# A change to a kernel

A Trainium2 kernel in Tile for eight cores. Each change is traced through the code before it is run; then its result is given, and at the end why.

## The inputs

From the reference program:

~~~python
kernel_name = 'mk_xattn_ffn_d1_seqx_r8_ecbbb5'
~~~

The reference program's inputs, by name, type and shape, before any split over the cores:

~~~text
x: bfloat16 [64, 128, 128]
ctx_768: bfloat16 [64, 77, 96]
L0_xattn_Wq: bfloat16 [128, 1024]
L0_xattn_Wk: bfloat16 [96, 1024]
L0_xattn_Wv: bfloat16 [96, 1024]
L0_xattn_Wo: bfloat16 [1024, 128]
L0_xattn_bo: bfloat16 [128]
L0_ffn_w_gate: bfloat16 [512, 128]
L0_ffn_w_up: bfloat16 [512, 128]
L0_ffn_w_down: bfloat16 [128, 512]
~~~

## The kernel

This version passes the check below.

~~~python
import concourse.bass as bass
import concourse.replica_groups as rg
from concourse import mybir
from concourse.masks import make_identity
BF = mybir.dt.bfloat16
F16 = mybir.dt.float16
F32 = mybir.dt.float32
I32 = mybir.dt.int32
ALU = mybir.AluOpType
ACTF = mybir.ActivationFunctionType
AX = mybir.AxisListType
ET = mybir.EngineType
ALL = ("core_a", "core_b", "hbm")
G = 4
NK = 77
LIMIT = 1e25
RND = 1536.0
def input_shard_spec():
    return {"x": (ALL, None, None), "ctx_768": (ALL, None, None)}
def peer(arm, logical):
    node = arm.node_id_4
    dst = rg.logical_to_physical_core_id(logical % 128, node)
    a = rg.CoreAddress.from_physical(dst)
    return a.pnc, a.rid, rg.get_dma_mask_from_physical(arm.pa.phys, dst)
def arrivals(arm):
    base, node = arm.logical - arm.logical % 8, arm.node_id_4
    me = rg.logical_to_physical_core_id(base % 128, node)
    return sum(
        rg.get_dma_mask_from_physical(rg.logical_to_physical_core_id((base + r) % 128, node), me).bit_count()
        for r in range(1, 8)
    )
def kernel(tc, ins, outs):
    nc = tc.nc
    out = outs[0]
    V, A, P, T, S = nc.vector, nc.scalar, nc.gpsimd, nc.tensor, nc.sync
    from contextlib import ExitStack
    with ExitStack() as es:
        cst = es.enter_context(tc.sbuf_pool(name="cst", bufs=1))
        wk = es.enter_context(tc.sbuf_pool(name="wk", bufs=3))
        ps = es.enter_context(tc.psum_pool(name="ps", bufs=2))
        recv = [cst.tile([128, 7, 256], BF, name=f"recv{g}") for g in range(G)]
        x_sb = cst.tile([128, G, 2, 128], BF, name="x_sb")
        ctx_sb = cst.tile([128, 5, 96], BF, name="ctx_sb")
        wq_sb = cst.tile([128, 1024], BF, name="wq_sb")
        wk_sb = cst.tile([128, 1024], BF, name="wk_sb")
        wv_sb = cst.tile([128, 1024], BF, name="wv_sb")
        wo_sb = cst.tile([128, 8, 128], BF, name="wo_sb")
        bo_sb = cst.tile([128, 128], BF, name="bo_sb")
        wf_sb = cst.tile([128, 3, 512], BF, name="wf_sb")
        x_v = ins["x"].rearrange("(g b) t d -> g (b t) d", g=G).rearrange("g (p j) d -> p g j d", j=2)
        c_v = ins["ctx_768"].rearrange("b k c -> (b k) c")
        S.dma_start(out=x_sb[:, 0:1], in_=x_v[:, 0:1])
        A.dma_start(out=ctx_sb[:, 0:4], in_=c_v[0:512].rearrange("(c p) d -> p c d", p=128))
        A.dma_start(out=ctx_sb[0:104, 4], in_=c_v[512:616])
        S.dma_start(out=wk_sb[0:96], in_=ins["L0_xattn_Wk"][:, :])
        S.dma_start(out=x_sb[:, 1:G], in_=x_v[:, 1:G])
        S.dma_start(out=wq_sb[:], in_=ins["L0_xattn_Wq"][:, :])
        A.dma_start(out=wv_sb[0:96], in_=ins["L0_xattn_Wv"][:, :])
        S.dma_start(out=wo_sb[:], in_=ins["L0_xattn_Wo"].rearrange("(c p) o -> p c o", p=128))
        P.memset(bo_sb[:], 0.0)
        S.dma_start(out=bo_sb[0:1, :], in_=ins["L0_xattn_bo"].rearrange("(o d) -> o d", o=1))
        S.dma_start(out=wf_sb[:, 0], in_=ins["L0_ffn_w_gate"].rearrange("(p c) d -> p (c d)", c=4))
        S.dma_start(out=wf_sb[:, 1], in_=ins["L0_ffn_w_up"].rearrange("(p c) d -> p (c d)", c=4))
        S.dma_start(out=wf_sb[:, 2], in_=ins["L0_ffn_w_down"][:, :])
        idb = cst.tile([128, 128], BF, name="idb")
        make_identity(nc, idb[:])
        idh = cst.tile([128, 128], F16, name="idh")
        one0 = cst.tile([128, 128], BF, name="one0")
        V.memset(one0[:], 1.0)
        onef = cst.tile([128, 128], F32, name="onef")
        P.memset(onef[:], 1.0)
        mhalf = cst.tile([128, G, 2], F32, name="mhalf")
        V.memset(mhalf[:], -0.5)
        wake = cst.tile([128, 1], F32, name="wake")
        A.activation(wake[:], one0[:, 0:1], ACTF.Exp)
        xnT = cst.tile([128, G, 256], BF, name="xnT")
        ctxT = cst.tile([128, 616], BF, name="ctxT")
        V.memset(wk_sb[96:128], 0.0)
        V.memset(wv_sb[96:128], 0.0)
        V.memset(ctxT[96:128], 0.0)
        QT = cst.tile([128, G, 8, 256], BF, name="QT")
        KT = cst.tile([128, G, 8, 154], BF, name="KT")
        VV = cst.tile([128, 8, 16, 66], BF, name="VV")
        V.memset(VV[64:128, 0:2], 0.0)
        ptb = [cst.tile([128, 2, 4, 128], BF, name=f"ptb{i}") for i in range(3)]
        V.memset(ptb[0][64:128], 0.0)
        P.memset(ptb[1][64:128], 0.0)
        P.memset(VV[0:NK, 0:2, :, 64:65], 1.0)
        P.tensor_copy(idh[:], idb[:])
        den = cst.tile([128, 8, 2, 2, 4], F32, name="den")
        x1 = cst.tile([128, G, 2, 128], F32, name="x1")
        wgu = cst.tile([128, 2, 512], BF, name="wgu")
        wd = cst.tile([128, 4, 128], BF, name="wd")
        xo = cst.tile([128, G, 256], BF, name="xo")
        ot = cst.tile([128, G, 8, 2, 2, 64], BF, name="ot")
        mv1 = cst.tile([128, G, 2, 2], F32, name="mv1")
        rs1 = cst.tile([128, G, 2], F32, name="rs1")
        nb1 = cst.tile([128, G, 2], F32, name="nb1")
        def evac(eng, dst, src):
            if eng is A:
                A.copy(dst, src)
            else:
                V.tensor_copy(dst, src)
        def stats(dst, src, nm):
            st = wk.tile([128, 2, 6], F32, name=f"st_{nm}", tag="st")
            for j in range(2):
                V.bn_stats(st[:, j], src[:, j])
            for j in range(2):
                V.bn_aggr(dst[:, j], st[:, j])
        st1 = cst.tile([128, G, 2, 6], F32, name="st1")
        def ln1_stats(g):
            for j in range(2):
                V.bn_stats(st1[:, g, j], x_sb[:, g, j])
            for j in range(2):
                V.bn_aggr(mv1[:, g, j], st1[:, g, j])
        def ln1_rstd(gs):
            V.tensor_scalar(rs1[:, gs], mv1[:, gs, :, 1], 1e-5, None, ALU.add)
            P.tensor_tensor(rs1[:, gs], rs1[:, gs], mhalf[:, gs], ALU.pow)
        def ln1_shift(gs):
            V.scalar_tensor_tensor(nb1[:, gs], mv1[:, gs, :, 0], -1.0, rs1[:, gs], ALU.mult, ALU.mult)
        xns = {}
        def ln1_apply(g, eng):
            xn = wk.tile([128, 2, 128], BF, name=f"xn{g}", tag="xn")
            for j in range(2):
                eng.tensor_scalar(xn[:, j], x_sb[:, g, j], rs1[:, g, j:j + 1], nb1[:, g, j:j + 1], ALU.mult, ALU.add)
            xns[g] = xn
        def ln1_t(g):
            xn = xns.pop(g)
            pt = ps.tile([128, 2, 128], BF, name=f"xt{g}", tag="sm", bufs=3)
            for j in range(2):
                T.transpose(pt[:, j], xn[:, j], idb[:])
            V.tensor_copy(xnT[:, g], pt[:].rearrange("p j t -> p (j t)"))
        def ctx_t():
            pt = ps.tile([96, 616], BF, name="ctxT_ps", tag="sm", bufs=3)
            for c in range(5):
                n = 128 if c < 4 else 104
                T.transpose(pt[:, c * 128:c * 128 + n], ctx_sb[0:n, c], idb[0:n, 0:n])
            A.copy(ctxT[0:96], pt[:])
        def qt(g, c, eng):
            pq = ps.tile([128, 2, 256], F32, name=f"q{g}{c}", tag="sm", bufs=3)
            for i in range(2):
                T.matmul(pq[:, i], wq_sb[:, bass.ts(2 * c + i, 128)], xnT[:, g], start=True, stop=True)
            evac(eng, QT[:, g, 2 * c:2 * c + 2], pq[:])
        def kt(g, c, eng):
            n = 3 if c < 2 else 2
            pk = ps.tile([128, 3, 154], F32, name=f"k{g}{c}", tag="sm", bufs=3)
            for i in range(n):
                T.matmul(pk[:, i], wk_sb[:, bass.ts(3 * c + i, 128)], ctxT[:, g * 154:(g + 1) * 154], start=True, stop=True)
            evac(eng, KT[:, g, 3 * c:3 * c + n], pk[:, 0:n])
        def vv(b, i, eng):
            pv = ps.tile([NK, 512], F32, name=f"v{b}{i}", tag="sm", bufs=3)
            T.matmul(pv[:], ctxT[:, b * NK:(b + 1) * NK], wv_sb[:, bass.ts(i, 512)], start=True, stop=True)
            evac(eng, VV[0:NK, b, 8 * i:8 * i + 8, 0:64], pv[:].rearrange("k (h d) -> k h d", d=64))
        pts, ons, pTs = {}, {}, {}
        sps, oks = {}, {}
        def scores(n):
            b, c = divmod(n, 2)
            g, hb = divmod(b, 2)
            sp = [ps.tile([NK, 4, 128], F32, name=f"s{n}{s}", tag="s", bufs=3) for s in range(2)]
            for i in range(4):
                for s in range(2):
                    pr = 4 * c + i
                    rows = slice(64 * s, 64 * s + 64)
                    T.matmul(
                        sp[s][:, i].rearrange("k (j p) -> k j p", j=2),
                        KT[rows, g, pr, hb * NK:(hb + 1) * NK],
                        QT[rows, g, pr].rearrange("d (j h p) -> d j h p", j=2, h=2)[:, :, hb],
                        start=True, stop=True,
                    )
            sps[n] = sp
        def expo(n, s):
            A.activation(ptb[n % 3][0:NK, s], sps[n][s][:], ACTF.Exp, scale=0.125)
        def heads_mm(n, s):
            b, c = divmod(n, 2)
            pt = ptb[n % 3]
            o = ps.tile([128, 4, 65], F32, name=f"o{n}{s}", tag="o", bufs=2)
            for i in range(4):
                T.matmul(o[:, i], pt[:, s, i], VV[:, b, 2 * (4 * c + i) + s, 0:65], start=True, stop=True)
            V.reciprocal(den[:, b, c, s], o[:, :, 64])
            oks[n, s] = o
        def heads_norm(n, s):
            b, c = divmod(n, 2)
            o = oks.pop((n, s))
            if c == 0 and s == 0:
                ons[b] = wk.tile([128, 2, 4, 2, 64], BF, name=f"on{b}", tag="on")
            V.tensor_tensor(
                ons[b][:, c, :, s], o[:, :, 0:64],
                den[:, b, c, s].unsqueeze(2).to_broadcast([128, 4, 64]), ALU.mult,
            )
            if c == 1 and s == 1:
                g, hb = divmod(b, 2)
                ob = ons.pop(b)
                for j in range(2):
                    S.dma_start_transpose(
                        out=ot[:, g, :, j, hb],
                        in_=ob[64 * j:64 * j + 64].rearrange("p c i s d -> p (c i s d)"),
                    )
        def wo(g):
            y = ps.tile([128, 2, 128], F32, name=f"y{g}", tag="sm", bufs=3)
            for j in range(2):
                for pr in range(8):
                    T.matmul(y[:, j], ot[:, g, pr, j].rearrange("p h t -> p (h t)"), wo_sb[:, pr], start=pr == 0, stop=False)
                T.matmul(y[:, j], one0[:], bo_sb[:], start=False, stop=True)
            V.tensor_tensor(x1[:, g], y[:], x_sb[:, g], ALU.add)
        asum = cst.tile([128, 3], F32, name="asum")
        wm = cst.tile([128, 3], F32, name="wm")
        wr = cst.tile([128, 3], F32, name="wr")
        t1s = []
        def ternary_sum(w):
            V.tensor_reduce(asum[:, w:w + 1], wf_sb[:, w], AX.X, ALU.add, apply_absolute_value=True)
        def ternary_mean():
            msum = ps.tile([128, 3], F32, name="msum", tag="sm", bufs=3)
            T.matmul(msum[:], onef[:], asum[:], start=True, stop=True)
            V.tensor_scalar(wm[:], msum[:], 1.0 / 65536, 1e-5, ALU.mult, ALU.max)
            V.reciprocal(wr[:], wm[:])
            for w in range(3):
                t1 = wk.tile([128, 512], F16, name=f"t1{w}", tag="t1")
                P.tensor_scalar(t1[:], wf_sb[:, w], wr[:, w:w + 1], RND, ALU.mult, ALU.add)
                t1s.append(t1)
        def ternary_clip(w):
            V.tensor_scalar(t1s[w][:], t1s[w][:], RND + 1.0, RND - 1.0, ALU.min, ALU.max)
        def ternary_b(w):
            t1 = t1s[w]
            pw = ps.tile([128, 4, 128], F16, name=f"pw{w}", tag="sm", bufs=3)
            for c in range(4):
                src = t1[:, bass.ts(c, 128)] if w < 2 else t1[:].rearrange("o (p c) -> o c p", c=4)[:, c]
                T.transpose(pw[:, c], src, idh[:])
            dst = wgu[:, w] if w < 2 else wd[:].rearrange("p c o -> p (c o)")
            V.tensor_scalar(dst, pw[:].rearrange("p c o -> p (c o)"), -RND, None, ALU.add)
        hqs, dhs = {}, {}
        mv2 = cst.tile([128, G, 2, 2], F32, name="mv2")
        st2 = cst.tile([128, G, 2, 6], F32, name="st2")
        rs2 = cst.tile([128, G, 2], F32, name="rs2")
        c2 = cst.tile([128, G, 2, 128], F32, name="c2")
        am2 = cst.tile([128, G, 2], F32, name="am2")
        ri2 = cst.tile([128, G, 2], F32, name="ri2")
        f2 = cst.tile([128, G, 2], F32, name="f2")
        dq2 = cst.tile([128, G, 3, 2], F32, name="dq2")
        q2 = cst.tile([128, 8, 128], F16, name="q2")
        def ffn_a(g):
            for j in range(2):
                V.bn_stats(st2[:, g, j], x1[:, g, j])
            for j in range(2):
                V.bn_aggr(mv2[:, g, j], st2[:, g, j])
            V.tensor_scalar(rs2[:, g], mv2[:, g, :, 1], 1e-5, None, ALU.add)
            for j in range(2):
                P.tensor_scalar(c2[:, g, j], x1[:, g, j], -1.0, mv2[:, g, j, 0:1], ALU.mult, ALU.add)
            P.tensor_tensor(rs2[:, g], rs2[:, g], mhalf[:, g], ALU.pow)
        def ffn_b(g):
            V.tensor_reduce(am2[:, g], c2[:, g], AX.X, ALU.max, apply_absolute_value=True)
            V.tensor_tensor(am2[:, g], am2[:, g], rs2[:, g], ALU.mult)
            V.tensor_scalar(am2[:, g], am2[:, g], 1e-5, None, ALU.max)
            V.reciprocal(ri2[:, g], am2[:, g])
            V.scalar_tensor_tensor(f2[:, g], ri2[:, g], -127.0, rs2[:, g], ALU.mult, ALU.mult)
            for w in range(2):
                P.tensor_scalar(dq2[:, g, w], am2[:, g], wm[:, w:w + 1], 1.0 / 127, ALU.mult, ALU.mult)
            P.tensor_scalar(dq2[:, g, 2], ri2[:, g], wr[:, 1:2], 1e-5, ALU.mult, ALU.mult)
        qTs, pus, sgs, hTs = {}, {}, {}, {}
        def quant_x(t):
            g, j = divmod(t, 2)
            P.tensor_scalar(q2[:, t], c2[:, g, j], f2[:, g, j:j + 1], RND, ALU.mult, ALU.add)
        def codes_t(t):
            pq = ps.tile([128, 128], F16, name=f"pq{t}", tag="sm", bufs=3)
            T.transpose(pq[:], q2[:, t], idh[:])
            qT = wk.tile([128, 128], BF, name=f"qT{t}", tag="qT")
            A.activation(qT[:], pq[:], ACTF.Copy, bias=-RND)
            qTs[t] = qT
        def gate_up(t):
            g, j = divmod(t, 2)
            qT = qTs.pop(t)
            pg = ps.tile([128, 512], F32, name=f"pg{t}", tag="s", bufs=3)
            T.matmul(pg[:], qT[:], wgu[:, 0], start=True, stop=True)
            pu = ps.tile([128, 512], F32, name=f"pu{t}", tag="s", bufs=3)
            T.matmul(pu[:], qT[:], wgu[:, 1], start=True, stop=True)
            sg = wk.tile([128, 512], F32, name=f"sg{t}", tag="sg")
            A.activation(sg[:], pg[:], ACTF.Silu, scale=dq2[:, g, 0, j:j + 1])
            pus[t], sgs[t] = pu, sg
        hs, ahs, ths = {}, {}, {}
        def hid_mul(t):
            h = wk.tile([128, 512], F32, name=f"h{t}", tag="h")
            V.tensor_tensor(h[:], sgs.pop(t)[:], pus.pop(t)[:], ALU.mult)
            hs[t] = h
        def hid_max(t):
            ah = wk.tile([128, 1], F32, name=f"ah{t}", tag="ah")
            V.tensor_reduce(ah[:], hs[t][:], AX.X, ALU.max, apply_absolute_value=True)
            ahs[t] = ah
        def hid_floor(t):
            g, j = divmod(t, 2)
            th = wk.tile([128, 1], F32, name=f"th{t}", tag="th")
            V.tensor_scalar(th[:], ahs.pop(t)[:], 1.0 / 127, dq2[:, g, 2, j:j + 1], ALU.mult, ALU.max)
            ths[t] = th
        def hid_q(t):
            g, j = divmod(t, 2)
            th = ths.pop(t)
            fh = wk.tile([128, 1], F32, name=f"fh{t}", tag="fh")
            V.reciprocal(fh[:], th[:])
            hq = wk.tile([128, 512], F16, name=f"hq{t}", tag="hq")
            P.tensor_scalar(hq[:], hs.pop(t)[:], fh[:], RND, ALU.mult, ALU.add)
            dh = wk.tile([128, 1], F32, name=f"dh{t}", tag="dh", bufs=4)
            P.tensor_scalar(dh[:], th[:], dq2[:, g, 1, j:j + 1], wm[:, 2:3], ALU.mult, ALU.mult)
            hqs[t], dhs[t] = hq, dh
        def hidden_t(t):
            hq = hqs.pop(t)
            ph = ps.tile([128, 4, 128], F16, name=f"ph{t}", tag="sm", bufs=3)
            for k in range(4):
                T.transpose(ph[:, k], hq[:, bass.ts(k, 128)], idh[:])
            hT = wk.tile([128, 4, 128], BF, name=f"hT{t}", tag="hTs")
            A.activation(hT[:], ph[:], ACTF.Copy, bias=-RND)
            hTs[t] = hT
        pys = {}
        def down(t):
            hT = hTs.pop(t)
            py = ps.tile([128, 128], F32, name=f"py{t}", tag="o", bufs=2)
            for k in range(4):
                T.matmul(py[:], hT[:, k], wd[:, k], start=k == 0, stop=k == 3)
            pys[t] = py
        def result(t):
            g, j = divmod(t, 2)
            V.scalar_tensor_tensor(xo[:, g, bass.ts(j, 128)], pys.pop(t)[:], dhs.pop(t)[:], x1[:, g, j], ALU.mult, ALU.add)
        gd = cst.tile([128, 2], F32, name="gd")
        gf = cst.tile([1, 2], F32, name="gf")
        gi = cst.tile([1, 1], I32, name="gi")
        def guard():
            V.tensor_reduce(gd[:, 0:1], den[:], AX.XYZW, ALU.max)
            V.tensor_reduce(gd[:, 1:2], den[:], AX.XYZW, ALU.min)
            V.reciprocal(gd[:, 1:2], gd[:, 1:2])
            V.tensor_scalar(gd[:], gd[:], LIMIT, None, ALU.is_le)
            pg = ps.tile([1, 2], F32, name="guard", tag="sm", bufs=3)
            T.matmul(pg[:], onef[:, 0:1], gd[:], start=True, stop=True)
            V.tensor_copy(gf[:], pg[:])
            V.tensor_tensor(gi[:], gf[:, 0:1], gf[:, 1:2], ALU.add)
            return nc.values_load(gi[:], engines=[ET.PE, ET.Activation, ET.DVE, ET.Pool, ET.SP], min_val=0, max_val=256)
        def safe_heads():
            with tc.For_i(0, G) as g:
                with tc.For_i(0, 8) as pr:
                    qz = wk.tile([128, 256], BF, name="qz", tag="qz")
                    V.tensor_copy(qz[:], QT[:, bass.ds(g, 1), bass.ds(pr, 1)].rearrange("d a b t -> d (a b t)"))
                    kz = wk.tile([128, 2, 154], BF, name="kz", tag="kz")
                    V.memset(kz[:], 0.0)
                    for s in range(2):
                        rows = slice(64 * s, 64 * s + 64)
                        V.tensor_copy(kz[rows, s], KT[rows, bass.ds(g, 1), bass.ds(pr, 1)].rearrange("d a b k -> d (a b k)"))
                    for j in range(2):
                        for hb in range(2):
                            nm = f"{j}{hb}"
                            pe = wk.tile([64, 2, NK], BF, name=f"gp{nm}", tag="gp")
                            mx = wk.tile([64, 3, 2], F32, name=f"gm{nm}", tag="gm")
                            for s in range(2):
                                sp = ps.tile([64, NK], F32, name=f"gs{nm}{s}", tag="s", bufs=3)
                                T.matmul(sp[:], qz[:, 128 * j + 64 * hb:128 * j + 64 * hb + 64], kz[:, s, hb * NK:(hb + 1) * NK], start=True, stop=True)
                                V.tensor_reduce(mx[:, 0, s:s + 1], sp[:], AX.X, ALU.max)
                                V.tensor_scalar(mx[:, 0, s:s + 1], mx[:, 0, s:s + 1], -0.125, None, ALU.mult)
                                A.activation(pe[:, s], sp[:], ACTF.Exp, scale=0.125, bias=mx[:, 0, s:s + 1])
                            V.tensor_reduce(mx[:, 1], pe[:], AX.X, ALU.add)
                            V.reciprocal(mx[:, 2], mx[:, 1])
                            pq = ps.tile([NK, 2, 64], BF, name=f"gt{nm}", tag="sm", bufs=3)
                            for s in range(2):
                                T.transpose(pq[:, s], pe[:, s], idb[0:64, 0:64])
                            pt = wk.tile([NK, 2, 64], BF, name=f"gq{nm}", tag="gq")
                            V.tensor_copy(pt[:], pq[:])
                            o = ps.tile([64, 2, 64], F32, name=f"go{nm}", tag="o", bufs=2)
                            for s in range(2):
                                vh = VV[0:NK, bass.ds(2 * g + hb, 1), bass.ds(2 * pr + s, 1), 0:64].rearrange("k a b e -> k (a b e)")
                                T.matmul(o[:, s], pt[:, s], vh, start=True, stop=True)
                            on = wk.tile([64, 2, 64], BF, name=f"gn{nm}", tag="gn")
                            for s in range(2):
                                V.tensor_scalar(on[:, s], o[:, s], mx[:, 2, s:s + 1], None, ALU.mult)
                            po = ps.tile([128, 64], BF, name=f"gr{nm}", tag="sm", bufs=3)
                            T.transpose(po[:], on[:].rearrange("t s e -> t (s e)"), idb[0:64, 0:64])
                            V.tensor_copy(ot[:, bass.ds(g, 1), bass.ds(pr, 1), j, hb].rearrange("d a b t -> d (a b t)"), po[:])
        warm = ps.tile([128, 8, 128], BF, name="warm", tag="sm", bufs=3)
        for i in range(24):
            T.transpose(warm[:, i % 8], idb[:], idb[:])
        es.enter_context(tc.manual_schedule(engines={ET.PE, ET.Activation, ET.DVE, ET.Pool}))
        nop = lambda: None
        ln1_stats(0)
        ln1_rstd(slice(0, 1))
        ln1_stats(1)
        ctx_t()
        kt(0, 0, A)
        kt(0, 1, A)
        kt(0, 2, A)
        ln1_shift(slice(0, 1))
        ln1_apply(0, V)
        ln1_t(0)
        vv(0, 0, A)
        ln1_stats(2)
        qt(0, 0, V)
        qt(0, 1, A)
        scores(0)
        expo(0, 0)
        expo(0, 1)
        ln1_stats(3)
        ln1_rstd(slice(1, G))
        qt(0, 2, V)
        vv(0, 1, A)
        qt(0, 3, V)
        ln1_shift(slice(1, G))
        ln1_apply(1, P)
        P.memset(ptb[2][64:128], 0.0)
        ln1_apply(2, P)
        ln1_apply(3, P)
        for b in range(2, 8):
            P.memset(VV[64:128, b], 0.0)
            P.memset(VV[0:NK, b, :, 64:65], 1.0)
        units = [[] for n in range(16)]
        units[0] = [lambda: vv(1, 0, A), lambda: vv(1, 1, V)]
        for g in range(1, G):
            units[4 * g - 4] += [lambda g=g: (ln1_t(g), kt(g, 0, A))][:1]
            units[4 * g - 3] += [lambda g=g: kt(g, 1, A), lambda g=g: qt(g, 0, V), lambda g=g: qt(g, 1, A)]
            units[4 * g - 2] += [lambda g=g: kt(g, 2, A), lambda g=g: qt(g, 2, V), lambda g=g: qt(g, 3, A)]
            units[4 * g - 1] += [lambda g=g: vv(2 * g, 0, A), lambda g=g: vv(2 * g, 1, V)]
            units[4 * g] += [lambda g=g: vv(2 * g + 1, 0, A), lambda g=g: vv(2 * g + 1, 1, V)]
        fill = [[] for n in range(16)]
        for w in range(3):
            fill[2 + w].append(lambda w=w: ternary_sum(w))
            fill[6 + w].append(lambda w=w: ternary_clip(w))
        units[12] += [lambda: ternary_b(0)]
        units[13] += [nop, lambda: ternary_b(1), nop]
        fill[13] += [lambda: wo(2)]
        units[14] += [lambda: ternary_b(2), nop, nop]
        units[15] += [nop, nop, nop]
        fill[5].append(ternary_mean)
        fill[5].append(lambda: wo(0))
        fill[9].append(lambda: wo(1))
        for g in range(G - 1):
            fill[4 * g + 6].append(lambda g=g: ffn_a(g))
            fill[4 * g + 7].append(lambda g=g: ffn_b(g))
        fill[13] += [lambda: quant_x(0), lambda: quant_x(1)]
        for n in range(16):
            u = units[n] + [nop] * 3
            if n < 15:
                scores(n + 1)
                expo(n + 1, 0)
            u[0]()
            heads_mm(n, 0)
            if n < 15:
                expo(n + 1, 1)
            u[1]()
            heads_norm(n, 0)
            heads_mm(n, 1)
            u[2]()
            for f in u[3:] + fill[n]:
                f()
            heads_norm(n, 1)
        A.activation(wake[:], wake[:], ACTF.Silu)
        quant_x(2)
        quant_x(3)
        ok = guard()
        with tc.If(ok < 256, preferred_fallthrough_block=False):
            safe_heads()
            for g in range(G - 1):
                wo(g)
                ffn_a(g)
                ffn_b(g)
            for t in range(4):
                quant_x(t)
        codes_t(0)
        codes_t(1)
        gate_up(0)
        codes_t(2)
        gate_up(1)
        hid_mul(0)
        o_v = out.rearrange("(r g b) t d -> g r (b t) d", r=8, g=G).rearrange("g r (p j) d -> g p r (j d)", j=2)
        with tc.collective(replica_groups=[list(range(8))], shared_outs=[r[:] for r in recv], sems=G) as cc:
            def send(g):
                for arm in tc.SwitchCoreId([ET.Pool, ET.SP]):
                    rank = arm.logical % 8
                    if rank == 0:
                        S.dma_start(out=o_v[g, :, 0], in_=xo[:, g])
                        cc.wait_entry_barrier(synchronizes=[recv[g][:]])
                        cc.wait_inc(cc.sems[g], arrivals(arm), acquire=[recv[g][:]])
                        S.dma_start(out=o_v[g, :, 1:8], in_=recv[g][:])
                    else:
                        pnc, rid, mask = peer(arm, arm.logical - rank)
                        cc.remote_dma(recv[g][:, rank - 1], xo[:, g], remote_sem=cc.sems[g],
                                      pid=pnc, routing_id=rid, dma_engine_mask=mask)
            for t in range(10):
                if t == 1:
                    wo(3)
                    ffn_a(3)
                if t == 2:
                    ffn_b(3)
                if t < 8:
                    hid_max(t)
                if t + 4 < 8:
                    quant_x(t + 4)
                if t + 3 < 8:
                    codes_t(t + 3)
                if t + 2 < 8:
                    gate_up(t + 2)
                if t >= 2:
                    down(t - 2)
                if t + 1 < 8:
                    hid_mul(t + 1)
                if t < 8:
                    hid_floor(t)
                if t >= 2:
                    result(t - 2)
                if t < 8:
                    hid_q(t)
                if 1 <= t < 9:
                    hidden_t(t - 1)
                if t >= 3 and t % 2:
                    send((t - 3) // 2)
~~~

## The check

Each version is built for the chip and then run in the instruction-level simulator with its race detector on. The run must end, and the outputs must be finite and agree with the reference within bounds. A version can fail by a data race, a semaphore race, a deadlock, NaN or inf, wrong values, a read of memory that it has not written, or a refusal by the build. The simulator fills memory that was never written with NaN and refuses most reads of bytes that still belong to an earlier tile. Tile gives a tile its slot at its first write; tiles of one tag take their slots in the order in which the code first writes them, while other ready work may be reordered; a deadlock over slots is found when the kernel is built.

## Change 1, to the kernel above

~~~diff
--- before.py
+++ after.py
@@ -57,8 +57,7 @@
         S.dma_start(out=wq_sb[:], in_=ins["L0_xattn_Wq"][:, :])
         A.dma_start(out=wv_sb[0:96], in_=ins["L0_xattn_Wv"][:, :])
         S.dma_start(out=wo_sb[:], in_=ins["L0_xattn_Wo"].rearrange("(c p) o -> p c o", p=128))
-        P.memset(bo_sb[:], 0.0)
-        S.dma_start(out=bo_sb[0:1, :], in_=ins["L0_xattn_bo"].rearrange("(o d) -> o d", o=1))
+        S.dma_start(out=bo_sb[:], in_=ins["L0_xattn_bo"].rearrange("(o d) -> o d", o=1).to_broadcast([128, 128]))
         S.dma_start(out=wf_sb[:, 0], in_=ins["L0_ffn_w_gate"].rearrange("(p c) d -> p (c d)", c=4))
         S.dma_start(out=wf_sb[:, 1], in_=ins["L0_ffn_w_up"].rearrange("(p c) d -> p (c d)", c=4))
         S.dma_start(out=wf_sb[:, 2], in_=ins["L0_ffn_w_down"][:, :])
@@ -195,13 +194,18 @@
                         out=ot[:, g, :, j, hb],
                         in_=ob[64 * j:64 * j + 64].rearrange("p c i s d -> p (c i s d)"),
                     )
-        def wo(g):
-            y = ps.tile([128, 2, 128], F32, name=f"y{g}", tag="sm", bufs=3)
-            for j in range(2):
-                for pr in range(8):
-                    T.matmul(y[:, j], ot[:, g, pr, j].rearrange("p h t -> p (h t)"), wo_sb[:, pr], start=pr == 0, stop=False)
-                T.matmul(y[:, j], one0[:], bo_sb[:], start=False, stop=True)
-            V.tensor_tensor(x1[:, g], y[:], x_sb[:, g], ALU.add)
+        xb = cst.tile([128, G, 2, 128], F32, name="xb")
+        def bias(g):
+            for j in range(2):
+                P.tensor_tensor(xb[:, g, j], x_sb[:, g, j], bo_sb[:], ALU.add)
+        ys = {}
+        def wo_mm(g, j):
+            if j == 0:
+                ys[g] = ps.tile([128, 2, 128], F32, name=f"y{g}", tag="sm", bufs=3)
+            for pr in range(8):
+                T.matmul(ys[g][:, j], ot[:, g, pr, j].rearrange("p h t -> p (h t)"), wo_sb[:, pr], start=pr == 0, stop=pr == 7)
+        def wo_add(g):
+            V.tensor_tensor(x1[:, g], ys.pop(g)[:], xb[:, g], ALU.add)
         asum = cst.tile([128, 3], F32, name="asum")
         wm = cst.tile([128, 3], F32, name="wm")
         wr = cst.tile([128, 3], F32, name="wr")
@@ -212,6 +216,7 @@
             msum = ps.tile([128, 3], F32, name="msum", tag="sm", bufs=3)
             T.matmul(msum[:], onef[:], asum[:], start=True, stop=True)
             V.tensor_scalar(wm[:], msum[:], 1.0 / 65536, 1e-5, ALU.mult, ALU.max)
+        def ternary_mean2():
             V.reciprocal(wr[:], wm[:])
             for w in range(3):
                 t1 = wk.tile([128, 512], F16, name=f"t1{w}", tag="t1")
@@ -237,24 +242,33 @@
         f2 = cst.tile([128, G, 2], F32, name="f2")
         dq2 = cst.tile([128, G, 3, 2], F32, name="dq2")
         q2 = cst.tile([128, 8, 128], F16, name="q2")
-        def ffn_a(g):
-            for j in range(2):
-                V.bn_stats(st2[:, g, j], x1[:, g, j])
-            for j in range(2):
-                V.bn_aggr(mv2[:, g, j], st2[:, g, j])
-            V.tensor_scalar(rs2[:, g], mv2[:, g, :, 1], 1e-5, None, ALU.add)
-            for j in range(2):
-                P.tensor_scalar(c2[:, g, j], x1[:, g, j], -1.0, mv2[:, g, j, 0:1], ALU.mult, ALU.add)
-            P.tensor_tensor(rs2[:, g], rs2[:, g], mhalf[:, g], ALU.pow)
-        def ffn_b(g):
-            V.tensor_reduce(am2[:, g], c2[:, g], AX.X, ALU.max, apply_absolute_value=True)
-            V.tensor_tensor(am2[:, g], am2[:, g], rs2[:, g], ALU.mult)
-            V.tensor_scalar(am2[:, g], am2[:, g], 1e-5, None, ALU.max)
-            V.reciprocal(ri2[:, g], am2[:, g])
-            V.scalar_tensor_tensor(f2[:, g], ri2[:, g], -127.0, rs2[:, g], ALU.mult, ALU.mult)
-            for w in range(2):
-                P.tensor_scalar(dq2[:, g, w], am2[:, g], wm[:, w:w + 1], 1.0 / 127, ALU.mult, ALU.mult)
-            P.tensor_scalar(dq2[:, g, 2], ri2[:, g], wr[:, 1:2], 1e-5, ALU.mult, ALU.mult)
+        qT2 = cst.tile([128, 8, 128], BF, name="qT2")
+        def ln2(g):
+            def stat():
+                for j in range(2):
+                    V.bn_stats(st2[:, g, j], x1[:, g, j])
+            def aggr():
+                for j in range(2):
+                    V.bn_aggr(mv2[:, g, j], st2[:, g, j])
+            def eps():
+                V.tensor_scalar(rs2[:, g], mv2[:, g, :, 1], 1e-5, None, ALU.add)
+                for j in range(2):
+                    P.tensor_scalar(c2[:, g, j], x1[:, g, j], -1.0, mv2[:, g, j, 0:1], ALU.mult, ALU.add)
+                P.tensor_tensor(rs2[:, g], rs2[:, g], mhalf[:, g], ALU.pow)
+            def amax():
+                V.tensor_reduce(am2[:, g], c2[:, g], AX.X, ALU.max, apply_absolute_value=True)
+            def scale():
+                V.tensor_tensor(am2[:, g], am2[:, g], rs2[:, g], ALU.mult)
+            def floor():
+                V.tensor_scalar(am2[:, g], am2[:, g], 1e-5, None, ALU.max)
+            def recip():
+                V.reciprocal(ri2[:, g], am2[:, g])
+            def factor():
+                V.scalar_tensor_tensor(f2[:, g], ri2[:, g], -127.0, rs2[:, g], ALU.mult, ALU.mult)
+                for w in range(2):
+                    P.tensor_scalar(dq2[:, g, w], am2[:, g], wm[:, w:w + 1], 1.0 / 127, ALU.mult, ALU.mult)
+                P.tensor_scalar(dq2[:, g, 2], ri2[:, g], wr[:, 1:2], 1e-5, ALU.mult, ALU.mult)
+            return [stat, aggr, eps, amax, scale, floor, recip, factor]
         qTs, pus, sgs, hTs = {}, {}, {}, {}
         def quant_x(t):
             g, j = divmod(t, 2)
@@ -262,16 +276,13 @@
         def codes_t(t):
             pq = ps.tile([128, 128], F16, name=f"pq{t}", tag="sm", bufs=3)
             T.transpose(pq[:], q2[:, t], idh[:])
-            qT = wk.tile([128, 128], BF, name=f"qT{t}", tag="qT")
-            A.activation(qT[:], pq[:], ACTF.Copy, bias=-RND)
-            qTs[t] = qT
+            A.activation(qT2[:, t], pq[:], ACTF.Copy, bias=-RND)
         def gate_up(t):
             g, j = divmod(t, 2)
-            qT = qTs.pop(t)
             pg = ps.tile([128, 512], F32, name=f"pg{t}", tag="s", bufs=3)
-            T.matmul(pg[:], qT[:], wgu[:, 0], start=True, stop=True)
+            T.matmul(pg[:], qT2[:, t], wgu[:, 0], start=True, stop=True)
             pu = ps.tile([128, 512], F32, name=f"pu{t}", tag="s", bufs=3)
-            T.matmul(pu[:], qT[:], wgu[:, 1], start=True, stop=True)
+            T.matmul(pu[:], qT2[:, t], wgu[:, 1], start=True, stop=True)
             sg = wk.tile([128, 512], F32, name=f"sg{t}", tag="sg")
             A.activation(sg[:], pg[:], ACTF.Silu, scale=dq2[:, g, 0, j:j + 1])
             pus[t], sgs[t] = pu, sg
@@ -317,19 +328,22 @@
         def result(t):
             g, j = divmod(t, 2)
             V.scalar_tensor_tensor(xo[:, g, bass.ts(j, 128)], pys.pop(t)[:], dhs.pop(t)[:], x1[:, g, j], ALU.mult, ALU.add)
-        gd = cst.tile([128, 2], F32, name="gd")
-        gf = cst.tile([1, 2], F32, name="gf")
+        gd = cst.tile([128, 4], F32, name="gd")
         gi = cst.tile([1, 1], I32, name="gi")
-        def guard():
-            V.tensor_reduce(gd[:, 0:1], den[:], AX.XYZW, ALU.max)
-            V.tensor_reduce(gd[:, 1:2], den[:], AX.XYZW, ALU.min)
-            V.reciprocal(gd[:, 1:2], gd[:, 1:2])
+        def guard_part(i):
+            part = den[:, 0:7] if i == 0 else den[:, 7:8]
+            V.tensor_reduce(gd[:, i:i + 1], part, AX.XYZW, ALU.max)
+            V.tensor_reduce(gd[:, 2 + i:3 + i], part, AX.XYZW, ALU.min)
+        def guard_flags():
+            V.reciprocal(gd[:, 2:4], gd[:, 2:4])
+        def guard_sum():
             V.tensor_scalar(gd[:], gd[:], LIMIT, None, ALU.is_le)
-            pg = ps.tile([1, 2], F32, name="guard", tag="sm", bufs=3)
-            T.matmul(pg[:], onef[:, 0:1], gd[:], start=True, stop=True)
-            V.tensor_copy(gf[:], pg[:])
-            V.tensor_tensor(gi[:], gf[:, 0:1], gf[:, 1:2], ALU.add)
-            return nc.values_load(gi[:], engines=[ET.PE, ET.Activation, ET.DVE, ET.Pool, ET.SP], min_val=0, max_val=256)
+            pg = ps.tile([1, 1], F32, name="guard", tag="sm", bufs=3)
+            for i in range(4):
+                T.matmul(pg[:], onef[:, 0:1], gd[:, i:i + 1], start=i == 0, stop=i == 3)
+            V.tensor_copy(gi[:], pg[:])
+        def guard_load():
+            return nc.values_load(gi[:], engines=[ET.PE, ET.Activation, ET.DVE, ET.Pool, ET.SP], min_val=0, max_val=512)
         def safe_heads():
             with tc.For_i(0, G) as g:
                 with tc.For_i(0, 8) as pr:
@@ -387,14 +401,14 @@
         ln1_stats(2)
         qt(0, 0, V)
         qt(0, 1, A)
+        qt(0, 2, V)
         scores(0)
         expo(0, 0)
+        qt(0, 3, A)
         expo(0, 1)
         ln1_stats(3)
         ln1_rstd(slice(1, G))
-        qt(0, 2, V)
-        vv(0, 1, A)
-        qt(0, 3, V)
+        vv(0, 1, V)
         ln1_shift(slice(1, G))
         ln1_apply(1, P)
         P.memset(ptb[2][64:128], 0.0)
@@ -403,58 +417,77 @@
         for b in range(2, 8):
             P.memset(VV[64:128, b], 0.0)
             P.memset(VV[0:NK, b, :, 64:65], 1.0)
+            if b % 2:
+                bias(b // 2)
         units = [[] for n in range(16)]
         units[0] = [lambda: vv(1, 0, A), lambda: vv(1, 1, V)]
         for g in range(1, G):
-            units[4 * g - 4] += [lambda g=g: (ln1_t(g), kt(g, 0, A))][:1]
+            units[4 * g - 4] += [lambda g=g: (ln1_t(g), kt(g, 0, A))]
             units[4 * g - 3] += [lambda g=g: kt(g, 1, A), lambda g=g: qt(g, 0, V), lambda g=g: qt(g, 1, A)]
             units[4 * g - 2] += [lambda g=g: kt(g, 2, A), lambda g=g: qt(g, 2, V), lambda g=g: qt(g, 3, A)]
-            units[4 * g - 1] += [lambda g=g: vv(2 * g, 0, A), lambda g=g: vv(2 * g, 1, V)]
+            units[4 * g - 1] += [lambda g=g: vv(2 * g, 0, A), lambda g=g: vv(2 * g, 1, V), nop]
             units[4 * g] += [lambda g=g: vv(2 * g + 1, 0, A), lambda g=g: vv(2 * g + 1, 1, V)]
-        fill = [[] for n in range(16)]
-        for w in range(3):
-            fill[2 + w].append(lambda w=w: ternary_sum(w))
-            fill[6 + w].append(lambda w=w: ternary_clip(w))
         units[12] += [lambda: ternary_b(0)]
         units[13] += [nop, lambda: ternary_b(1), nop]
-        fill[13] += [lambda: wo(2)]
-        units[14] += [lambda: ternary_b(2), nop, nop]
+        units[14] += [nop, lambda: ternary_b(2), nop]
         units[15] += [nop, nop, nop]
-        fill[5].append(ternary_mean)
-        fill[5].append(lambda: wo(0))
-        fill[9].append(lambda: wo(1))
+        later = [(2, lambda: ternary_sum(0)), (3, lambda: ternary_sum(1)), (4, lambda: ternary_sum(2))]
+        bias(0)
         for g in range(G - 1):
-            fill[4 * g + 6].append(lambda g=g: ffn_a(g))
-            fill[4 * g + 7].append(lambda g=g: ffn_b(g))
-        fill[13] += [lambda: quant_x(0), lambda: quant_x(1)]
+            later += [(4 * g + 5, lambda g=g: wo_mm(g, 0)), (4 * g + 5, lambda g=g: wo_mm(g, 1)), (4 * g + 6, lambda g=g: wo_add(g))]
+            if g == 0:
+                later += [(6, ternary_mean), (6, ternary_mean2)]
+            later += [(4 * g + 6, f) for f in ln2(g)]
+            if g == 1:
+                later += [(11, lambda w=w: ternary_clip(w)) for w in range(3)]
+            if g == 1:
+                later += [(12, lambda: quant_x(0)), (12, lambda: quant_x(1)), (13, lambda: quant_x(2)), (13, lambda: quant_x(3))]
+        def slot(n):
+            if later and later[0][0] <= n:
+                later.pop(0)[1]()
         for n in range(16):
-            u = units[n] + [nop] * 3
+            u = units[n]
             if n < 15:
                 scores(n + 1)
                 expo(n + 1, 0)
             u[0]()
             heads_mm(n, 0)
+            slot(n)
             if n < 15:
                 expo(n + 1, 1)
             u[1]()
             heads_norm(n, 0)
+            slot(n)
             heads_mm(n, 1)
+            slot(n)
             u[2]()
-            for f in u[3:] + fill[n]:
-                f()
+            if n == 15:
+                guard_part(1)
+                slot(n)
+                guard_flags()
+                slot(n)
+                slot(n)
+                guard_sum()
             heads_norm(n, 1)
+            if n == 14:
+                guard_part(0)
+            slot(n)
+        while later:
+            slot(15)
         A.activation(wake[:], wake[:], ACTF.Silu)
-        quant_x(2)
-        quant_x(3)
-        ok = guard()
-        with tc.If(ok < 256, preferred_fallthrough_block=False):
+        ok = guard_load()
+        with tc.If(ok < 512, preferred_fallthrough_block=False):
             safe_heads()
             for g in range(G - 1):
-                wo(g)
-                ffn_a(g)
-                ffn_b(g)
+                wo_mm(g, 0)
+                wo_mm(g, 1)
+                wo_add(g)
+                for f in ln2(g):
+                    f()
             for t in range(4):
                 quant_x(t)
+            A.activation(wake[:], wake[:], ACTF.Silu)
+        A.activation(wake[:], wake[:], ACTF.Silu)
         codes_t(0)
         codes_t(1)
         gate_up(0)
@@ -476,13 +509,18 @@
                         cc.remote_dma(recv[g][:, rank - 1], xo[:, g], remote_sem=cc.sems[g],
                                       pid=pnc, routing_id=rid, dma_engine_mask=mask)
             for t in range(10):
-                if t == 1:
-                    wo(3)
-                    ffn_a(3)
+                if t == 0:
+                    wo_mm(3, 0)
+                    wo_mm(3, 1)
+                    wo_add(3)
+                    late = ln2(3)
+                    late.pop(0)()
                 if t == 2:
-                    ffn_b(3)
+                    late.pop(0)()
                 if t < 8:
                     hid_max(t)
+                if t < 2:
+                    late.pop(0)()
                 if t + 4 < 8:
                     quant_x(t + 4)
                 if t + 3 < 8:
@@ -493,8 +531,12 @@
                     down(t - 2)
                 if t + 1 < 8:
                     hid_mul(t + 1)
+                if t < 2:
+                    late.pop(0)()
                 if t < 8:
                     hid_floor(t)
+                if t < 2:
+                    late.pop(0)()
                 if t >= 2:
                     result(t - 2)
                 if t < 8:
~~~

### Trace

1. Hunks in order.
   - `bo_sb`: the memset and row-0 load become one load of a 128-row broadcast.
   - `wo` becomes `bias` (Pool writes new `xb`, 4096 B), `wo_mm(g, j)` (tag "sm", handle kept in `ys`) and `wo_add`.
   - `ternary_mean` splits in two.
   - `ffn_a`/`ffn_b` become the eight closures of `ln2`.
   - `qT` of pool `wk` becomes resident `qT2` (2048 B).
   - The guard becomes parts, with `gd` [128, 4], `gi` and threshold 512.
   - The prologue moves `qt(0, 2)`, `qt(0, 3)` and `vv(0, 1)`.
   - `units`/`fill` become three-entry units plus the `later` queue drained by `slot`.
   - The `If` body and the tail around `t == 0..2` are reworded.

2. Is the bias load legal, and is every row written? The source is [1, 128] in DRAM stretched to [128, 128], so its partition step is 0. The Trainium skill allows a DMA source to repeat and objects only to a destination that names an element twice. The destination `bo_sb[:]` names each element once. The dtype matches, because the old load on the same queue went into the same tile. All 128 rows are now written by the load alone, so the removed memset leaves no gap.

3. Is `xb` written before it is read? In the loop `for b in range(2, 8)`, odd b = 3, 5, 7 gives `bias(1)`, `bias(2)`, `bias(3)`. `bias(0)` stands alone after `later` is created. All four precede trip n = 0. Pool reads `x_sb` and `bo_sb` from SBUF only and writes F32 to SBUF, which is legal. `wo_add` has one PSUM input (`ys`) and one SBUF input.

4. Do the two groups in y's bank hurt each other? The bank holds j = 0 and j = 1, 512 B each. Group j = 0 ends at pr = 7 before j = 1 issues its `start=True`. That start clears bits and no data, so finished j = 0 sums stay. The split puts other matmuls between the two, but those go to other banks.

5. `later` run by hand, four `slot` calls a trip.
   - n = 2, 3, 4: sums 0, 1, 2. n = 5: `wo_mm(0, 0)`, `wo_mm(0, 1)`.
   - n = 6: `wo_add(0)`, mean, mean2, stat. n = 7: aggr, eps, amax, scale. n = 8: floor, recip, factor.
   - n = 9: `wo_mm(1, 0)`, `wo_mm(1, 1)`. n = 10: `wo_add(1)`, stat, aggr, eps. n = 11: amax, scale, floor, recip.
   - n = 12: factor, clip 0, clip 1, then clip 2 at the end. n = 13: `quant_x(0..3)`.
   - n = 14: `wo_mm(2, 0)`, `wo_mm(2, 1)`, `wo_add(2)`, stat. n = 15: the remaining seven in its seven calls.

6. Does any consumer come too early? `ternary_b(0)` is the third entry of `units[12]`, behind the two `vv` entries, so it runs after the third slot call, where clip 0 and clip 1 are done. `ternary_b(1)` is in n = 13, `ternary_b(2)` in n = 14, and clip 2 ended n = 12. `factor` for g = 0 reads `wm` and `wr`, made in n = 6. `quant_x(2)` reads `f2[:, 1]`, made at the start of n = 12. `wo_mm(0)` in n = 5 reads `ot` of b = 0, 1, whose transposes are issued by the end of n = 3; for g = 2 the last is n = 11 against n = 14. Order holds.

7. Does every unit have three entries, now that the `[nop] * 3` padding is gone? `units[0]`, `[4]` and `[8]` are two `vv` plus the `ln1_t` entry. `units[3]`, `[7]` and `[11]` have a `nop`. `units[12]` gains `ternary_b(0)`; 13 to 15 are written with three. No index runs off.

8. Can holding y block tag "sm" (3 banks)? y0 is first written in n = 5 slot 1 and released by `wo_add(0)` in n = 6 slot 1. Between come `qt(2, 0)`, `qt(2, 1)` and `kt(2, 2)`. `kt(2, 2)` is the third after y0, so it needs a bank again. With y0 held, the bank of `qt(2, 0)` is released by its Vector copy in n = 5, which stands before anything in n = 6. Would a strict rotation hand it y0's bank instead? Then PE would wait on `wo_add(0)`, which follows `V.reciprocal` of `heads_mm(6, 0)` on Vector, and that would be a cycle. Slots however come from a free pool, and y0 is not free then, so the released bank serves. g = 1 has the same shape. For g = 2 only `ternary_b(2)` comes between.

9. The prologue: `scores(0)` needs pairs 0 to 3, that is `qt(0, 0)` and `qt(0, 1)`, both before it. `scores(1)` needs `qt(0, 2)` and `qt(0, 3)`, before trip 0. `heads_mm(0)` reads heads 0 to 7 from `vv(0, 0)`; `heads_mm(1)` reads `vv(0, 1)`. Evacuations are in traced order on ACT and Vector, so no wait points forward.

10. The guard. Part 0 covers `den[:, 0:7]`, complete after n = 13, and runs at the end of 14. Part 1 covers `den[:, 7:8]`, written in n = 14 and by both `heads_mm(15, s)`, and runs after them. Columns 0, 1 are maxima and 2, 3 minima; `guard_flags` inverts 2:4; all four are written before `is_le`. Four accumulating matmuls give 4 × 128 = 512 in a [1, 1] F32 cell, with `start` only at i = 0. The copy to I32 is exact and matches `ok < 512` and `max_val=512`.

11. The tail pops. t = 0: stat, aggr, eps, amax. t = 1: scale, floor, recip. t = 2: factor at the top. That is eight. `quant_x(6)` at t = 2 reads `f2[:, 3]` after factor; `quant_x(4)` at t = 0 reads group 2, finished in n = 15. `gate_up(6)` at t = 4 reads `dq2[:, 3]` later still. `qT2[:, t]` is written by `codes_t(t)` before `gate_up(t)`.

12. The `If` body recomputes x1, c2, f2, dq2 and q2 for groups 0 to 2 from the new `ot`, using fresh `ys` entries; earlier ones were popped. The Silu on `wake` reads written bytes.

13. The riskiest access is y held across `kt(2, 2)`; the Vector copy of `qt(2, 0)` frees another bank before it. No step found a read before its write or an operand the engine may not take. The forecast is a pass, with the remaining doubt on the "sm" slot choice.

Verdict before the run: it passes the check (chance of passing: 85 in 100).

### Result

The version passed the check.

## Why change 1 passed

A near version read memory that it had not written, or went out of bounds:

~~~text
concourse.bass_interp.WorkerFailure: Worker process crashed during simulation: 1 (exit code 1), 2 (exit code 1), 3 (exit code 1), 4 (exit code 1), 5 (exit code 1), 6 (exit code 1), 7 (exit code 1), 8 (exit code 1)
Worker 1 raised RuntimeError: Attempt to read data for sbuf tensor gd_181 (id: 56) accessed memory that's partially uninitialized
(The other workers' errors are in this exception's `raised`, and on stderr.)
~~~

From that version to this one:

~~~diff
--- before.py
+++ after.py
@@ -443,5 +443,4 @@
             if g == 1:
                 later += [(12, lambda: quant_x(0)), (12, lambda: quant_x(1)), (13, lambda: quant_x(2)), (13, lambda: quant_x(3))]
-        later += [(14, lambda: guard_part(0))]
         def slot(n):
             if later and later[0][0] <= n:
@@ -465,12 +464,15 @@
             if n == 15:
                 guard_part(1)
-                while later:
-                    slot(n)
-                    if len(later) == 3:
-                        guard_flags()
-                    if len(later) == 1:
-                        guard_sum()
+                slot(n)
+                guard_flags()
+                slot(n)
+                slot(n)
+                guard_sum()
             heads_norm(n, 1)
+            if n == 14:
+                guard_part(0)
             slot(n)
+        while later:
+            slot(15)
         A.activation(wake[:], wake[:], ACTF.Silu)
         ok = guard_load()
~~~

The easiest place to break is the guard tile `gd`. `V.reciprocal(gd[:, 2:4], gd[:, 2:4])` reads columns 2 and 3; column 2 comes only from `guard_part(0)` and column 3 from `guard_part(1)`. In this version `if n == 14: guard_part(0)` stands in trip 14 outside the queue, after `den[:, 0:7]` was finished in trip 13. `guard_part(1)` follows `heads_mm(15, 1)`. So all four columns exist before `guard_flags` and `guard_sum`.

In the near version `guard_part(0)` was the last entry of `later`, behind all of `ln2(2)`. Trip 15 began with eight entries: aggr, eps, amax, scale, floor, recip, factor, `guard_part(0)`. Three `slot` calls left five. The loop popped scale, then floor; three remained, so `guard_flags` ran with `guard_part(0)` still queued. Column 2 was unwritten, which fits "sbuf tensor gd_181 ... partially uninitialized". The message names the tile, not the instruction, so the reciprocal is the likely reader. `guard_sum` too came before `guard_part(0)`.

The deciding rule comes from the message and the check: a Vector instruction's read of never-written SBUF bytes is refused. The order comes from the code: `later` pops strictly from the front, so its 14 is only an earliest trip.

On a chip. No chip run of this version is shown, and a pass in the simulator leaves that open.

The trace in hindsight. The forecast was right. Step 10 decided it: it places `guard_part(0)` at the end of trip 14 and `guard_part(1)` after both `heads_mm(15, s)`, and finds all four columns written before use. Step 5's queue count, recounted, agrees: seven entries in trip 15's seven calls. Step 12 overstates one item: in the `If` body `for t in range(4): quant_x(t)` rewrites `q2` for groups 0 and 1 only, and group 2's codes are first made in the tail by `quant_x(4)` and `quant_x(5)`; this does no harm. Step 13 names the y bank of tag "sm" as the riskiest access rather than `gd`. The pass settles that doubt for the build: the three "sm" banks suffice with y0 held across `qt(2, 0)`, `qt(2, 1)` and `kt(2, 2)`. Step 8's premise that slots come from a free pool rests on the tool, not on a printed line of the kernel.

To carry over. When work is moved into a front-popped queue drained at fixed points, count which entries have been popped at each direct call beside it, and check that every column the call reads was written by then; an entry's trip number is only its earliest time.
